# A change to a kernel

A Trainium2 kernel in Tile for eight cores. Each change is traced through the code before it is run; then its result is given, and at the end why.

## The reference

~~~python
import numpy as np
import jax
import jax.numpy as jnp
def _softmax(x, axis=-1):
    return jax.nn.softmax(x, axis=axis)
def _gelu(x):
    return jax.nn.gelu(x, approximate=True)
def _silu(x):
    return jax.nn.silu(x)
def _sigmoid(x):
    return jax.nn.sigmoid(x)
def _layernorm(x, axis=-1, eps=1e-5):
    m = jnp.mean(x, axis=axis, keepdims=True)
    v = jnp.var(x, axis=axis, keepdims=True)
    return (x - m) / jnp.sqrt(v + eps)
def _scatter_add(tgt, idx, src, axis=0):
    return tgt.at[idx].add(src)
def _segment_sum(src, seg, n):
    return jax.ops.segment_sum(src, seg, n)
kernel_name = 'mk_adj_preln_d2_adj_128_8f1b4a'
def setup_float32(seed: int = 0):
    np.random.seed(seed)
    _w = jnp.asarray
    def _rec_inputs():
        import jax
        import jax.numpy as jnp
        _gk = jax.random.key(0)
        x = 7.22e-05 + 1 * jax.random.normal(jax.random.fold_in(_gk, 1), (16, 1024, 128), jnp.float32)
        _a = jax.random.bernoulli(jax.random.fold_in(_gk, 2), 0.015625, (1024, 1024))
        _a = jnp.logical_or(_a, jnp.eye(1024, dtype=bool))
        _af = _a.astype(jnp.float32)
        _af = _af * jax.random.uniform(jax.random.fold_in(_gk, 3), (1024, 1024), jnp.float32, 0.05, 1)
        adj = _af
        return x, adj
    x, adj = _rec_inputs()
    def _L0_gnn_setup():
        import jax, jax.numpy as jnp
        import numpy as np
        B, N, C_IN, C_OUT = (8, 8192, 128, 128)
        key = jax.random.key(0)
        k1, k2, k3, k4 = jax.random.split(key, 4)
        stdv = 1.0 / np.sqrt(C_OUT)
        X = jax.random.normal(k1, (B, N, C_IN), dtype=jnp.float32)
        adj = jax.random.uniform(k2, (N, N), dtype=jnp.float32)
        weight = jax.random.uniform(k3, (C_IN, C_OUT), minval=-stdv, maxval=stdv, dtype=jnp.float32)
        bias = jax.random.uniform(k4, (C_OUT,), minval=-stdv, maxval=stdv, dtype=jnp.float32)
        return {'X': X, 'adj': adj, 'weight': weight, 'bias': bias}
    _L0_gnn_all = _L0_gnn_setup()
    _L0_gnn_in = {k: v for k, v in _L0_gnn_all.items() if k in ('weight', 'bias', )}
    del _L0_gnn_all
    def _L1_gnn_setup():
        import jax, jax.numpy as jnp
        import numpy as np
        B, N, D = (32, 1024, 128)
        TIME_STEP = 5
        key = jax.random.key(0)
        ks = jax.random.split(key, 12)
        s2 = 1.0 / np.sqrt(2 * D)
        s1 = 1.0 / np.sqrt(D)
        return {'input': jax.random.normal(ks[0], (B, N, D), jnp.float32), 'in_matrix': jax.random.uniform(ks[1], (N, N), jnp.float32), 'out_matrix': jax.random.uniform(ks[2], (N, N), jnp.float32), 'w3_w': jax.random.normal(ks[3], (D, 2 * D), jnp.float32) * s2, 'w3_b': jnp.zeros((D,), jnp.float32), 'u3_w': jax.random.normal(ks[4], (D, D), jnp.float32) * s1, 'u3_b': jnp.zeros((D,), jnp.float32), 'w4_w': jax.random.normal(ks[5], (D, 2 * D), jnp.float32) * s2, 'w4_b': jnp.zeros((D,), jnp.float32), 'w5_w': jax.random.normal(ks[6], (D, 2 * D), jnp.float32) * s2, 'w5_b': jnp.zeros((D,), jnp.float32), 'u5_w': jax.random.normal(ks[7], (D, D), jnp.float32) * s1, 'u5_b': jnp.zeros((D,), jnp.float32), 'time_step': TIME_STEP}
    _L1_gnn_all = _L1_gnn_setup()
    _L1_gnn_in = {k: v for k, v in _L1_gnn_all.items() if k in ('w3_w', 'w3_b', 'u3_w', 'u3_b', 'w4_w', 'w4_b', 'w5_w', 'w5_b', 'u5_w', 'u5_b', )}
    del _L1_gnn_all
    return {
        "x": x,
        "adj": adj,
        "L0_gnn_weight": _L0_gnn_in["weight"],
        "L0_gnn_bias": _L0_gnn_in["bias"],
        "L1_gnn_w3_w": _L1_gnn_in["w3_w"],
        "L1_gnn_w3_b": _L1_gnn_in["w3_b"],
        "L1_gnn_u3_w": _L1_gnn_in["u3_w"],
        "L1_gnn_u3_b": _L1_gnn_in["u3_b"],
        "L1_gnn_w4_w": _L1_gnn_in["w4_w"],
        "L1_gnn_w4_b": _L1_gnn_in["w4_b"],
        "L1_gnn_w5_w": _L1_gnn_in["w5_w"],
        "L1_gnn_w5_b": _L1_gnn_in["w5_b"],
        "L1_gnn_u5_w": _L1_gnn_in["u5_w"],
        "L1_gnn_u5_b": _L1_gnn_in["u5_b"],
    }
def reference_float32(x, adj, L0_gnn_weight, L0_gnn_bias, L1_gnn_w3_w, L1_gnn_w3_b, L1_gnn_u3_w, L1_gnn_u3_b, L1_gnn_w4_w, L1_gnn_w4_b, L1_gnn_w5_w, L1_gnn_w5_b, L1_gnn_u5_w, L1_gnn_u5_b):
    import jax
    import jax.numpy as jnp
    def _L0_gnn_ref(X, adj, weight, bias):
        import jax, jax.numpy as jnp
        import numpy as np
        B, N, C_IN, C_OUT = (8, 8192, 128, 128)
        support = jnp.einsum('bnc,co->bno', X, weight)
        out = jnp.einsum('nm,bmo->bno', adj, support)
        return out + bias
    def _L1_gnn_ref(input, in_matrix, out_matrix, w3_w, w3_b, u3_w, u3_b, w4_w, w4_b, w5_w, w5_b, u5_w, u5_b, time_step):
        import jax, jax.numpy as jnp
        import numpy as np
        B, N, D = (32, 1024, 128)
        TIME_STEP = 5
        def step(h, _):
            m_in = jnp.einsum('nm,bmd->bnd', in_matrix, h)
            m_out = jnp.einsum('nm,bmd->bnd', out_matrix, h)
            av = jnp.concatenate([m_in, m_out], axis=-1)
            u3 = h @ u3_w.T + u3_b
            z = jax.nn.sigmoid(av @ w3_w.T + w3_b + u3)
            r = jax.nn.sigmoid(av @ w4_w.T + w4_b + u3)
            hv = jnp.tanh(av @ w5_w.T + w5_b + (r * h @ u5_w.T + u5_b))
            h = (1.0 - z) * h + z * hv
            return (h, None)
        h, _ = jax.lax.scan(step, input, None, length=time_step)
        return h
    h = jnp.maximum(_layernorm(x, axis=-1), 0.0)
    x = x + _L0_gnn_ref(h, adj, L0_gnn_weight, L0_gnn_bias)
    h = jnp.maximum(_layernorm(x, axis=-1), 0.0)
    x = x + _L1_gnn_ref(h, adj, adj, L1_gnn_w3_w, L1_gnn_w3_b, L1_gnn_u3_w, L1_gnn_u3_b, L1_gnn_w4_w, L1_gnn_w4_b, L1_gnn_w5_w, L1_gnn_w5_b, L1_gnn_u5_w, L1_gnn_u5_b, 5)
    return x
_drawn_inputs = setup_float32
def setup_float32(seed=0):
    import zlib
    import numpy as np
    out = dict(_drawn_inputs(seed))
    spreads = {'L1_gnn_w3_b': (0.0, 0.1),
     'L1_gnn_u3_b': (0.0, 0.1),
     'L1_gnn_w4_b': (0.0, 0.8),
     'L1_gnn_w5_b': (0.0, 0.1),
     'L1_gnn_u5_b': (0.0, 0.1)}
    factors = {}
    for name, (base, spread) in spreads.items():
        noise = np.random.default_rng([zlib.crc32(name.encode()), seed]).standard_normal(out[name].shape)
        drawn = base * np.exp(spread * noise) if base else spread * noise
        out[name] = jnp.asarray(drawn.astype(out[name].dtype))
    for name, factor in factors.items():
        out[name] = (out[name] * factor).astype(out[name].dtype)
    return out
def setup_inputs():
    return {k: jnp.asarray(v).astype(jnp.bfloat16) for k, v in setup_float32(0).items()}
def reference(**inputs):
    out = reference_float32(**{k: v.astype(jnp.float32) for k, v in inputs.items()})
    return jax.tree.map(lambda v: v.astype(jnp.bfloat16), out)
~~~

## The kernel

This version passes the check below.

~~~python
from contextlib import ExitStack
from concourse import bass, mybir
from concourse.libnrt import ArmIdentity
from concourse.masks import make_identity
from concourse.kernels.custom_comms.operand import get_peer_info
BF = mybir.dt.bfloat16
F16 = mybir.dt.float16
F32 = mybir.dt.float32
ACT = mybir.ActivationFunctionType
ALU = mybir.AluOpType
EPS = 1e-5
N, D, NB, NT, NH = 1024, 128, 2, 8, 2
HN = N // NH
STEPS = 5
CORES = 8
ARMS = 128
def input_shard_spec():
    return {"x": (("core_a", "core_b", "hbm"), None, None)}
def kernel(tc, ins, outs):
    nc = tc.nc
    x, adj, out = ins["x"][:, :, :], ins["adj"][:, :], outs[0][:, :, :]
    with ExitStack() as es:
        cst = es.enter_context(tc.tile_pool(name="cst", bufs=1))
        wk = es.enter_context(tc.tile_pool(name="wk", bufs=3))
        ps = es.enter_context(tc.tile_pool(name="ps", bufs=2, space=bass.MemoryType.PSUM))
        ident = cst.tile([128, 128], BF, name="ident")
        make_identity(nc, ident[:])
        identh = cst.tile([128, 128], F16, name="identh")
        nc.gpsimd.tensor_copy(identh[:], ident[:])
        nhalf = cst.tile([128, NT], F32, name="nhalf")
        nc.gpsimd.memset(nhalf[:], -0.5)
        xs = [cst.tile([128, NT, D], BF, name=f"xs{b}") for b in range(NB)]
        adjn = [cst.tile([128, N], BF, name=f"adjn{t}") for t in range(NT)]
        adj_v = adj.rearrange("(p t) m -> p t m", t=NT)
        def load_x(eng, b):
            eng.dma_start(out=xs[b][:], in_=x[b].rearrange("(p t) d -> p t d", t=NT))
        load_x(nc.sync, 0)
        nc.scalar.dma_start(out=adjn[0][:], in_=adj_v[:, 0, :])
        nc.sync.dma_start(out=adjn[1][:], in_=adj_v[:, 1, :])
        load_x(nc.scalar, 1)
        for t in range(2, NT):
            (nc.sync if t % 2 == 0 else nc.scalar).dma_start(out=adjn[t][:], in_=adj_v[:, t, :])
        w0 = cst.tile([128, D], BF, name="w0")
        w3 = cst.tile([128, 2 * D], BF, name="w3")
        w4 = cst.tile([128, 2 * D], BF, name="w4")
        w5 = cst.tile([128, 2 * D], BF, name="w5")
        u3 = cst.tile([128, D], BF, name="u3")
        u5 = cst.tile([128, D], BF, name="u5")
        b0 = cst.tile([128, D], BF, name="b0")
        bias = cst.tile([128, 5], BF, name="bias")
        nc.sync.dma_start(out=b0[:], in_=ins["L0_gnn_bias"][:].rearrange("(a d) -> a d", a=1).broadcast_to([128, D]))
        for t, n in ((w0, "L0_gnn_weight"), (w4, "L1_gnn_w4_w"), (w3, "L1_gnn_w3_w"), (w5, "L1_gnn_w5_w"),
                     (u3, "L1_gnn_u3_w"), (u5, "L1_gnn_u5_w")):
            nc.sync.dma_start(out=t[:], in_=ins[n][:, :])
        for i, n in enumerate(("w3_b", "w4_b", "w5_b", "u3_b", "u5_b")):
            nc.sync.dma_start(out=bias[:, i:i + 1], in_=ins["L1_gnn_" + n][:].rearrange("(d a) -> d a", a=1))
        def ln_stats(src, n):
            st = wk.tile([128, n, 6], F32, name=f"st{n}")
            mv = wk.tile([128, n, 2], F32, name=f"mv{n}")
            ve = wk.tile([128, n], F32, name=f"ve{n}")
            rs = wk.tile([128, n], F32, name=f"rs{n}")
            nm = wk.tile([128, n], F32, name=f"nm{n}")
            for t in range(n):
                nc.vector.bn_stats(out=st[:, t, :], in_=src[:, t, :])
                nc.vector.bn_aggr(out=mv[:, t, :], in_=st[:, t, :])
            nc.vector.tensor_scalar_add(ve[:], mv[:, :, 1], EPS)
            nc.gpsimd.tensor_tensor(out=rs[:], in0=ve[:], in1=nhalf[:, :n], op=ALU.pow)
            nc.vector.scalar_tensor_tensor(out=nm[:], in0=mv[:, :, 0], scalar=-1.0, in1=rs[:], op0=ALU.mult, op1=ALU.mult)
            return rs, nm
        def norm_act(dst, src, rs, nm, t):
            nc.scalar.activation(out=dst, in_=src, func=ACT.Relu, bias=nm[:, t:t + 1], scale=rs[:, t:t + 1])
        def norm_ts(eng, dst, src, rs, nm, t):
            eng.tensor_scalar(dst, src, rs[:, t:t + 1], nm[:, t:t + 1], op0=ALU.mult, op1=ALU.add)
        h0 = [cst.tile([128, NT, D], BF, name=f"h0{b}") for b in range(NB)]
        for b in range(NB):
            rs, nm = ln_stats(xs[b], NT)
            eng = nc.vector if b == 0 else nc.gpsimd
            for t in range(4):
                norm_act(h0[b][:, t], xs[b][:, t], rs, nm, t)
            for t in range(4, NT):
                norm_ts(eng, h0[b][:, t], xs[b][:, t], rs, nm, t)
            eng.tensor_scalar_max(h0[b][:, 4:NT], h0[b][:, 4:NT], 0.0)
        adjT = [cst.tile([128, NT, 512], BF, name=f"adjT{hf}") for hf in range(NH)]
        for tn in range(NT):
            v = adjn[tn][:].rearrange("p (q t) -> p t q", t=NT)
            p = ps.tile([128, NT, 128], BF, name="T")
            for j in range(NT):
                nc.tensor.transpose(p[:, j], v[:, j], ident[:])
            d = adjT[tn // 4][:, :, (tn % 4) * 128:(tn % 4 + 1) * 128]
            if tn % 4 == 3:
                nc.scalar.copy(d, p[:])
            else:
                nc.vector.tensor_copy(d, p[:])
        xb = [cst.tile([128, NT, D], F32, name=f"xb{b}") for b in range(NB)]
        for b in range(NB):
            for t in range(NT):
                nc.gpsimd.tensor_add(xb[b][:, t], xs[b][:, t], b0[:])
        wT = {}
        w3s = cst.tile([128, D], F32, name="w3s")
        w4s = cst.tile([128, D], F32, name="w4s")
        wb = cst.tile([128, 5, D], F16, name="wb")
        nc.gpsimd.tensor_add(w3s[:], w3[:, 0:D], w3[:, D:2 * D])
        nc.gpsimd.tensor_add(w4s[:], w4[:, 0:D], w4[:, D:2 * D])
        nc.gpsimd.tensor_copy(wb[:, 0], w4s[:])
        nc.gpsimd.tensor_sub(wb[:, 1], w3s[:], w4s[:])
        nc.gpsimd.tensor_add(wb[:, 2], w5[:, 0:D], w5[:, D:2 * D])
        for i, (n, s, dt, idn) in enumerate((("w4", wb[:, 0], F16, identh), ("wd", wb[:, 1], F16, identh),
                                             ("w5", wb[:, 2], F16, identh), ("u3", u3[:], BF, ident), ("u5", u5[:], BF, ident))):
            p = ps.tile([128, 128], dt, name="T")
            nc.tensor.transpose(p[:], s, idn[:])
            wT[n] = cst.tile([128, 128], dt, name="wT" + n)
            nc.scalar.copy(wT[n][:], p[:])
        bz = cst.tile([128, 3], F32, name="bz")
        nc.gpsimd.tensor_add(bz[:, 0:1], bias[:, 0:1], bias[:, 3:4])
        nc.gpsimd.tensor_add(bz[:, 1:2], bias[:, 1:2], bias[:, 3:4])
        nc.gpsimd.tensor_add(bz[:, 2:3], bias[:, 2:3], bias[:, 4:5])
        def prop(hn, hf):
            m = ps.tile([128, HN], F32, name="M")
            for t in range(NT):
                nc.tensor.matmul(m[:], lhsT=hn[t // 4][:, t % 4, :], rhs=adjT[hf][:, t, :], start=(t == 0), stop=(t == NT - 1))
            mT = wk.tile([128, HN], BF, name="mT")
            nc.vector.tensor_copy(mT[:], m[:])
            return mT
        x1 = [[cst.tile([128, 4, D], F32, name=f"x1_{b}{hf}") for hf in range(NH)] for b in range(NB)]
        hN = [[[cst.tile([128, 4, D], F16, name=f"hN{i}{b}{hf}") for hf in range(NH)] for b in range(NB)] for i in range(2)]
        hT = [[cst.tile([128, HN], F16, name=f"hT{b}{hf}") for hf in range(NH)] for b in range(NB)]
        for b in range(NB):
            for hf in range(NH):
                mT = prop([h0[b][:, 0:4], h0[b][:, 4:8]], hf)
                p = ps.tile([128, 4, 128], F32, name="G")
                for j in range(4):
                    nc.tensor.matmul(p[:, j], lhsT=mT[:, j * 128:(j + 1) * 128], rhs=w0[:], start=True, stop=True)
                nc.vector.tensor_add(x1[b][hf][:], p[:], xb[b][:, hf * 4:hf * 4 + 4])
                rs, nm = ln_stats(x1[b][hf], 4)
                for t in range(4):
                    norm_act(hN[0][b][hf][:, t], x1[b][hf][:, t], rs, nm, t)
                p = ps.tile([128, 4, 128], F16, name="T")
                for j in range(4):
                    nc.tensor.transpose(p[:, j], hN[0][b][hf][:, j], identh[:])
                nc.vector.tensor_copy(hT[b][hf][:], p[:].rearrange("p a b -> p (a b)"))
        res = [[cst.tile([128, HN], BF, name=f"res{b}{hf}") for hf in range(NH)] for b in range(NB)]
        for s in range(STEPS):
            for b in range(NB):
                for hf in range(NH):
                    mT = prop([t[:] for t in hN[s % 2][b]], hf)
                    h = hT[b][hf][:]
                    G = ps.tile([128, HN], F32, name="G")
                    nc.tensor.matmul(G[:], lhsT=wT["u3"][:], rhs=h, start=True, stop=False)
                    nc.tensor.matmul(G[:], lhsT=wT["w4"][:], rhs=mT[:], start=False, stop=True)
                    r = wk.tile([128, HN], F16, name="r")
                    nc.scalar.activation(out=r[:], in_=G[:], func=ACT.Sigmoid, bias=bz[:, 1:2])
                    rh = wk.tile([128, HN], F16, name="rh")
                    nc.vector.tensor_mul(rh[:], r[:], h)
                    nc.tensor.matmul(G[:], lhsT=wT["wd"][:], rhs=mT[:], start=False, stop=True, skip_group_check=True)
                    z = wk.tile([128, HN], F16, name="z")
                    nc.scalar.activation(out=z[:], in_=G[:], func=ACT.Sigmoid, bias=bz[:, 0:1])
                    C = ps.tile([128, HN], F32, name="C")
                    nc.tensor.matmul(C[:], lhsT=wT["w5"][:], rhs=mT[:], start=True, stop=False)
                    nc.tensor.matmul(C[:], lhsT=wT["u5"][:], rhs=rh[:], start=False, stop=True)
                    hv = wk.tile([128, HN], F16, name="hv")
                    nc.scalar.activation(out=hv[:], in_=C[:], func=ACT.Tanh, bias=bz[:, 2:3])
                    df = wk.tile([128, HN], F16, name="df")
                    nc.vector.tensor_sub(df[:], hv[:], h)
                    nc.vector.tensor_mul(df[:], df[:], z[:])
                    nc.vector.tensor_add(h, df[:], h)
                    p = ps.tile([128, 4, 128], F16, name="T")
                    for j in range(4):
                        nc.tensor.transpose(p[:, j], hT[b][hf][:, j * 128:(j + 1) * 128], identh[:])
                    if s < STEPS - 1:
                        nc.vector.tensor_copy(hN[(s + 1) % 2][b][hf][:], p[:])
                    else:
                        nc.vector.tensor_add(res[b][hf][:].rearrange("p (t d) -> p t d", d=D), p[:], x1[b][hf][:])
        pa_of = {}
        for k in range(ARMS):
            a = ArmIdentity(k, n=ARMS)
            pa_of[a.logical] = a.pa
        every = [[cst.tile([128, CORES, HN], BF, name=f"every{b}{hf}") for hf in range(NH)] for b in range(NB)]
        out_v = out.rearrange("(r b) (p h f) d -> b h p r (f d)", b=NB, h=NH, f=4)
        with tc.collective(replica_groups=[list(range(CORES))], sems=4,
                           shared_outs=[every[b][hf][:] for b in range(NB) for hf in range(NH)]) as cc:
            for b in range(NB):
                for hf in range(NH):
                    sem = cc.sems[b * NH + hf]
                    for arm in tc.SwitchCoreId([mybir.EngineType.Pool, mybir.EngineType.SP], n=ARMS):
                        rank = arm.logical % CORES
                        root = pa_of[arm.logical - rank]
                        if rank:
                            peer = get_peer_info(arm.pa, root)
                            cc.remote_dma(every[b][hf][:, rank, :], res[b][hf][:], remote_sem=sem, pid=peer.peer_pid,
                                          routing_id=peer.peer_routing_id, dma_engine_mask=peer.peer_dma_mask)
                        else:
                            total = 0
                            cc.wait_entry_barrier(synchronizes=[])
                            for k in range(1, CORES):
                                total += bin(get_peer_info(pa_of[arm.logical + k], root).peer_dma_mask).count("1")
                            cc.wait_inc(sem, total, acquire=[every[b][hf][:]])
                            nc.sync.dma_start(out=out_v[b, hf, :, 0, :], in_=res[b][hf][:])
                            nc.sync.dma_start(out=out_v[b, hf, :, 1:, :], in_=every[b][hf][:, 1:, :])
~~~

## The check

Each version is built for the chip and then run in the instruction-level simulator with its race detector on. The run must end, and the outputs must be finite and agree with the reference within bounds. A version can fail by a data race, a semaphore race, a deadlock, NaN or inf, wrong values, a read of memory that it has not written, or a refusal by the build. The simulator fills memory that was never written with NaN and refuses most reads of bytes that still belong to an earlier tile. Tile gives a tile its slot at its first write; tiles of one tag take their slots in the order in which the code first writes them, while other ready work may be reordered; a deadlock over slots is found when the kernel is built.

## Change 1, to the kernel above

~~~diff
--- before.py
+++ after.py
@@ -8,6 +8,7 @@
 F32 = mybir.dt.float32
 ACT = mybir.ActivationFunctionType
 ALU = mybir.AluOpType
+ENG = mybir.EngineType
 EPS = 1e-5
 N, D, NB, NT, NH = 1024, 128, 2, 8, 2
 HN = N // NH
@@ -19,27 +20,16 @@
 def kernel(tc, ins, outs):
     nc = tc.nc
     x, adj, out = ins["x"][:, :, :], ins["adj"][:, :], outs[0][:, :, :]
+    pe, dve, act, pool, sp = nc.tensor, nc.vector, nc.scalar, nc.gpsimd, nc.sync
     with ExitStack() as es:
         cst = es.enter_context(tc.tile_pool(name="cst", bufs=1))
         wk = es.enter_context(tc.tile_pool(name="wk", bufs=3))
-        ps = es.enter_context(tc.tile_pool(name="ps", bufs=2, space=bass.MemoryType.PSUM))
-        ident = cst.tile([128, 128], BF, name="ident")
-        make_identity(nc, ident[:])
-        identh = cst.tile([128, 128], F16, name="identh")
-        nc.gpsimd.tensor_copy(identh[:], ident[:])
-        nhalf = cst.tile([128, NT], F32, name="nhalf")
-        nc.gpsimd.memset(nhalf[:], -0.5)
+        ps = es.enter_context(tc.tile_pool(name="ps", bufs=1, space=bass.MemoryType.PSUM))
+        es.enter_context(tc.manual_schedule(engines={ENG.PE, ENG.DVE, ENG.Activation, ENG.Pool, ENG.SP}))
         xs = [cst.tile([128, NT, D], BF, name=f"xs{b}") for b in range(NB)]
         adjn = [cst.tile([128, N], BF, name=f"adjn{t}") for t in range(NT)]
         adj_v = adj.rearrange("(p t) m -> p t m", t=NT)
-        def load_x(eng, b):
-            eng.dma_start(out=xs[b][:], in_=x[b].rearrange("(p t) d -> p t d", t=NT))
-        load_x(nc.sync, 0)
-        nc.scalar.dma_start(out=adjn[0][:], in_=adj_v[:, 0, :])
-        nc.sync.dma_start(out=adjn[1][:], in_=adj_v[:, 1, :])
-        load_x(nc.scalar, 1)
-        for t in range(2, NT):
-            (nc.sync if t % 2 == 0 else nc.scalar).dma_start(out=adjn[t][:], in_=adj_v[:, t, :])
+        x_v = x.rearrange("b (p t) d -> b p t d", t=NT)
         w0 = cst.tile([128, D], BF, name="w0")
         w3 = cst.tile([128, 2 * D], BF, name="w3")
         w4 = cst.tile([128, 2 * D], BF, name="w4")
@@ -48,151 +38,418 @@
         u5 = cst.tile([128, D], BF, name="u5")
         b0 = cst.tile([128, D], BF, name="b0")
         bias = cst.tile([128, 5], BF, name="bias")
-        nc.sync.dma_start(out=b0[:], in_=ins["L0_gnn_bias"][:].rearrange("(a d) -> a d", a=1).broadcast_to([128, D]))
+        sp.dma_start(out=xs[0][:, 0:4], in_=x_v[0, :, 0:4])
+        sp.dma_start(out=xs[0][:, 4:8], in_=x_v[0, :, 4:8])
+        for t in range(4):
+            sp.dma_start(out=adjn[t][:], in_=adj_v[:, t, :])
+        sp.dma_start(out=xs[1][:], in_=x_v[1])
+        for t in range(4, NT):
+            sp.dma_start(out=adjn[t][:], in_=adj_v[:, t, :])
+        sp.dma_start(out=b0[:], in_=ins["L0_gnn_bias"][:].rearrange("(a d) -> a d", a=1).broadcast_to([128, D]))
         for t, n in ((w0, "L0_gnn_weight"), (w4, "L1_gnn_w4_w"), (w3, "L1_gnn_w3_w"), (w5, "L1_gnn_w5_w"),
                      (u3, "L1_gnn_u3_w"), (u5, "L1_gnn_u5_w")):
-            nc.sync.dma_start(out=t[:], in_=ins[n][:, :])
+            sp.dma_start(out=t[:], in_=ins[n][:, :])
         for i, n in enumerate(("w3_b", "w4_b", "w5_b", "u3_b", "u5_b")):
-            nc.sync.dma_start(out=bias[:, i:i + 1], in_=ins["L1_gnn_" + n][:].rearrange("(d a) -> d a", a=1))
-        def ln_stats(src, n):
-            st = wk.tile([128, n, 6], F32, name=f"st{n}")
-            mv = wk.tile([128, n, 2], F32, name=f"mv{n}")
-            ve = wk.tile([128, n], F32, name=f"ve{n}")
-            rs = wk.tile([128, n], F32, name=f"rs{n}")
-            nm = wk.tile([128, n], F32, name=f"nm{n}")
-            for t in range(n):
-                nc.vector.bn_stats(out=st[:, t, :], in_=src[:, t, :])
-                nc.vector.bn_aggr(out=mv[:, t, :], in_=st[:, t, :])
-            nc.vector.tensor_scalar_add(ve[:], mv[:, :, 1], EPS)
-            nc.gpsimd.tensor_tensor(out=rs[:], in0=ve[:], in1=nhalf[:, :n], op=ALU.pow)
-            nc.vector.scalar_tensor_tensor(out=nm[:], in0=mv[:, :, 0], scalar=-1.0, in1=rs[:], op0=ALU.mult, op1=ALU.mult)
-            return rs, nm
-        def norm_act(dst, src, rs, nm, t):
-            nc.scalar.activation(out=dst, in_=src, func=ACT.Relu, bias=nm[:, t:t + 1], scale=rs[:, t:t + 1])
-        def norm_ts(eng, dst, src, rs, nm, t):
-            eng.tensor_scalar(dst, src, rs[:, t:t + 1], nm[:, t:t + 1], op0=ALU.mult, op1=ALU.add)
-        h0 = [cst.tile([128, NT, D], BF, name=f"h0{b}") for b in range(NB)]
-        for b in range(NB):
-            rs, nm = ln_stats(xs[b], NT)
-            eng = nc.vector if b == 0 else nc.gpsimd
-            for t in range(4):
-                norm_act(h0[b][:, t], xs[b][:, t], rs, nm, t)
-            for t in range(4, NT):
-                norm_ts(eng, h0[b][:, t], xs[b][:, t], rs, nm, t)
-            eng.tensor_scalar_max(h0[b][:, 4:NT], h0[b][:, 4:NT], 0.0)
-        adjT = [cst.tile([128, NT, 512], BF, name=f"adjT{hf}") for hf in range(NH)]
-        for tn in range(NT):
+            sp.dma_start(out=bias[:, i:i + 1], in_=ins["L1_gnn_" + n][:].rearrange("(d a) -> d a", a=1))
+        eps = cst.tile([128, 1], F32, name="eps")
+        warm = cst.tile([128, 1], F32, name="warm")
+        dve.memset(eps[:], EPS)
+        act.activation(out=warm[:], in_=eps[:], func=ACT.Sqrt)
+        ident = cst.tile([128, 128], BF, name="ident")
+        make_identity(nc, ident[:])
+        identh = cst.tile([128, 128], F16, name="identh")
+        pool.tensor_copy(identh[:], ident[:])
+        class LN:
+            def __init__(self, src, dst, n):
+                self.src, self.dst, self.n = src, dst, n
+                self.st = wk.tile([128, n, 6], F32, name=f"st{n}")
+                self.mv = wk.tile([128, n, 2], F32, name=f"mv{n}")
+                self.sd = wk.tile([128, n], F32, name=f"sd{n}")
+                self.rs = wk.tile([128, n], F32, name=f"rs{n}")
+                self.nm = wk.tile([128, n], F32, name=f"nm{n}")
+            def stats(self, ts):
+                for t in ts:
+                    dve.bn_stats(out=self.st[:, t, :], in_=self.src[:, t, :])
+                for t in ts:
+                    dve.bn_aggr(out=self.mv[:, t, :], in_=self.st[:, t, :])
+            def sqrt(self):
+                act.activation(out=self.sd[:], in_=self.mv[:, :, 1], func=ACT.Sqrt, bias=eps[:])
+            def coef(self):
+                dve.reciprocal(self.rs[:], self.sd[:])
+                dve.scalar_tensor_tensor(out=self.nm[:], in0=self.mv[:, :, 0], scalar=-1.0, in1=self.rs[:],
+                                         op0=ALU.mult, op1=ALU.mult)
+            def norm_act(self, ts):
+                for t in ts:
+                    act.activation(out=self.dst[:, t], in_=self.src[:, t], func=ACT.Relu,
+                                   bias=self.nm[:, t:t + 1], scale=self.rs[:, t:t + 1])
+            def norm_ts(self, eng, ts):
+                for t in ts:
+                    eng.tensor_scalar(self.dst[:, t], self.src[:, t], self.rs[:, t:t + 1], self.nm[:, t:t + 1],
+                                      op0=ALU.mult, op1=ALU.add)
+            def relu(self, a, b):
+                dve.tensor_scalar_max(self.dst[:, a:b], self.dst[:, a:b], 0.0)
+        adjT = [cst.tile([128, NT, HN], BF, name=f"adjT{hf}") for hf in range(NH)]
+        tp = {}
+        def adj_t(tn):
             v = adjn[tn][:].rearrange("p (q t) -> p t q", t=NT)
-            p = ps.tile([128, NT, 128], BF, name="T")
+            tp[tn] = ps.tile([128, NT, 128], BF, name=f"tp{tn}", tag=("T0", "T1", "C0", "C1")[tn % 4])
             for j in range(NT):
-                nc.tensor.transpose(p[:, j], v[:, j], ident[:])
+                pe.transpose(tp[tn][:, j], v[:, j], ident[:])
+        def adj_c(tn, eng):
             d = adjT[tn // 4][:, :, (tn % 4) * 128:(tn % 4 + 1) * 128]
-            if tn % 4 == 3:
-                nc.scalar.copy(d, p[:])
+            if eng is act:
+                act.copy(d, tp[tn][:])
             else:
-                nc.vector.tensor_copy(d, p[:])
+                dve.tensor_copy(d, tp[tn][:])
+        M, G, C, T = {}, {}, {}, {}
+        mTs = {}
+        def prop(hn, b, c, ks, tag, lo=None, w=HN):
+            lo = c * HN if lo is None else lo
+            if (b, c) not in M:
+                M[b, c] = ps.tile([128, w], F32, name=f"M{b}{c}", tag=tag)
+            for k in ks:
+                pe.matmul(M[b, c][:], lhsT=hn(k), rhs=adjT[lo // HN][:, k, lo % HN:lo % HN + w], start=(k == 0), stop=(k == NT - 1))
+        def m_copy(eng, b, c, w=HN):
+            mTs[b, c] = wk.tile([128, w], BF, name=f"mT{w}")
+            if eng is act:
+                act.copy(mTs[b, c][:], M.pop((b, c))[:])
+            else:
+                dve.tensor_copy(mTs[b, c][:], M.pop((b, c))[:])
+        h0 = [cst.tile([128, NT, D], F16, name=f"h0{b}") for b in range(NB)]
         xb = [cst.tile([128, NT, D], F32, name=f"xb{b}") for b in range(NB)]
-        for b in range(NB):
-            for t in range(NT):
-                nc.gpsimd.tensor_add(xb[b][:, t], xs[b][:, t], b0[:])
+        ln = [LN(xs[b], h0[b], NT) for b in range(NB)]
+        h0k = [lambda k, b=b: h0[b][:, k] for b in range(NB)]
+        ln[0].stats(range(0, 4))
+        ln[0].stats(range(4, 8))
+        adj_t(0)
+        adj_c(0, act)
+        ln[0].sqrt()
+        adj_t(1)
+        adj_c(1, dve)
+        ln[0].coef()
+        ln[0].norm_act(range(0, 4))
+        ln[0].norm_ts(pool, (6, 7))
+        ln[0].norm_ts(dve, (4, 5))
+        adj_t(2)
+        adj_c(2, dve)
+        adj_t(3)
+        ln[0].relu(4, 8)
+        adj_c(3, dve)
+        prop(h0k[0], 0, 0, range(0, 4), "M0")
+        ln[1].stats(range(0, 4))
+        adj_t(4)
+        adj_c(4, act)
+        ln[1].stats(range(4, 8))
+        prop(h0k[0], 0, 0, range(4, 8), "M0")
+        adj_t(5)
+        ln[1].sqrt()
+        adj_c(5, dve)
+        ln[1].coef()
+        m_copy(act, 0, 0)
+        adj_t(6)
+        adj_c(6, dve)
+        ln[1].norm_ts(pool, range(4, 8))
+        adj_t(7)
+        adj_c(7, dve)
+        ln[1].norm_act(range(0, 4))
+        ln[1].relu(4, 8)
+        x1 = [[cst.tile([128, 4, D], F32, name=f"x1_{b}{hf}") for hf in range(NH)] for b in range(NB)]
+        hN = [[cst.tile([128, 4, D], F16, name=f"hN{b}{hf}") for hf in range(NH)] for b in range(NB)]
+        hT = [[cst.tile([128, HN], F16, name=f"hT{b}{hf}") for hf in range(NH)] for b in range(NB)]
+        Wp = {}
+        def w0_mm(b, hf):
+            Wp[b, hf] = ps.tile([128, 4, D], F32, name=f"Wp{b}{hf}", tag=f"G{hf}")
+            mT = mTs.pop((b, hf))
+            for j in range(4):
+                pe.matmul(Wp[b, hf][:, j], lhsT=mT[:, j * 128:(j + 1) * 128], rhs=w0[:], start=True, stop=True)
+        ln2 = {}
+        def x1_add(b, hf):
+            dve.tensor_add(x1[b][hf][:], Wp[b, hf][:], xb[b][:, hf * 4:hf * 4 + 4])
+            l = ln2[b, hf] = LN(x1[b][hf], hN[b][hf], 4)
+            l.stats(range(4))
+            l.sqrt()
+            l.coef()
+            l.norm_act(range(4))
+        def to_hT_pe(b, hf):
+            T[b, hf] = ps.tile([128, 4, 128], F16, name=f"Ta{b}{hf}", tag=f"T{hf}")
+            for j in range(4):
+                pe.transpose(T[b, hf][:, j], hN[b][hf][:, j], identh[:])
+        def to_hT_copy(b, hf):
+            dve.tensor_copy(hT[b][hf][:], T.pop((b, hf))[:].rearrange("p a b -> p (a b)"))
         wT = {}
+        wb = cst.tile([128, 3, D], F16, name="wb")
         w3s = cst.tile([128, D], F32, name="w3s")
         w4s = cst.tile([128, D], F32, name="w4s")
-        wb = cst.tile([128, 5, D], F16, name="wb")
-        nc.gpsimd.tensor_add(w3s[:], w3[:, 0:D], w3[:, D:2 * D])
-        nc.gpsimd.tensor_add(w4s[:], w4[:, 0:D], w4[:, D:2 * D])
-        nc.gpsimd.tensor_copy(wb[:, 0], w4s[:])
-        nc.gpsimd.tensor_sub(wb[:, 1], w3s[:], w4s[:])
-        nc.gpsimd.tensor_add(wb[:, 2], w5[:, 0:D], w5[:, D:2 * D])
-        for i, (n, s, dt, idn) in enumerate((("w4", wb[:, 0], F16, identh), ("wd", wb[:, 1], F16, identh),
-                                             ("w5", wb[:, 2], F16, identh), ("u3", u3[:], BF, ident), ("u5", u5[:], BF, ident))):
-            p = ps.tile([128, 128], dt, name="T")
-            nc.tensor.transpose(p[:], s, idn[:])
-            wT[n] = cst.tile([128, 128], dt, name="wT" + n)
-            nc.scalar.copy(wT[n][:], p[:])
         bz = cst.tile([128, 3], F32, name="bz")
-        nc.gpsimd.tensor_add(bz[:, 0:1], bias[:, 0:1], bias[:, 3:4])
-        nc.gpsimd.tensor_add(bz[:, 1:2], bias[:, 1:2], bias[:, 3:4])
-        nc.gpsimd.tensor_add(bz[:, 2:3], bias[:, 2:3], bias[:, 4:5])
-        def prop(hn, hf):
-            m = ps.tile([128, HN], F32, name="M")
-            for t in range(NT):
-                nc.tensor.matmul(m[:], lhsT=hn[t // 4][:, t % 4, :], rhs=adjT[hf][:, t, :], start=(t == 0), stop=(t == NT - 1))
-            mT = wk.tile([128, HN], BF, name="mT")
-            nc.vector.tensor_copy(mT[:], m[:])
-            return mT
-        x1 = [[cst.tile([128, 4, D], F32, name=f"x1_{b}{hf}") for hf in range(NH)] for b in range(NB)]
-        hN = [[[cst.tile([128, 4, D], F16, name=f"hN{i}{b}{hf}") for hf in range(NH)] for b in range(NB)] for i in range(2)]
-        hT = [[cst.tile([128, HN], F16, name=f"hT{b}{hf}") for hf in range(NH)] for b in range(NB)]
-        for b in range(NB):
-            for hf in range(NH):
-                mT = prop([h0[b][:, 0:4], h0[b][:, 4:8]], hf)
-                p = ps.tile([128, 4, 128], F32, name="G")
-                for j in range(4):
-                    nc.tensor.matmul(p[:, j], lhsT=mT[:, j * 128:(j + 1) * 128], rhs=w0[:], start=True, stop=True)
-                nc.vector.tensor_add(x1[b][hf][:], p[:], xb[b][:, hf * 4:hf * 4 + 4])
-                rs, nm = ln_stats(x1[b][hf], 4)
-                for t in range(4):
-                    norm_act(hN[0][b][hf][:, t], x1[b][hf][:, t], rs, nm, t)
-                p = ps.tile([128, 4, 128], F16, name="T")
-                for j in range(4):
-                    nc.tensor.transpose(p[:, j], hN[0][b][hf][:, j], identh[:])
-                nc.vector.tensor_copy(hT[b][hf][:], p[:].rearrange("p a b -> p (a b)"))
-        res = [[cst.tile([128, HN], BF, name=f"res{b}{hf}") for hf in range(NH)] for b in range(NB)]
+        def xb_pool(b, hf):
+            pool.tensor_add(xb[b][:, hf * 4:hf * 4 + 4], xs[b][:, hf * 4:hf * 4 + 4],
+                            b0[:].rearrange("p (a d) -> p a d", a=1).broadcast_to([128, 4, D]))
+        def w_pool():
+            pool.tensor_add(w4s[:], w4[:, 0:D], w4[:, D:2 * D])
+            pool.tensor_add(w3s[:], w3[:, 0:D], w3[:, D:2 * D])
+            pool.tensor_copy(wb[:, 0], w4s[:])
+            pool.tensor_sub(wb[:, 1], w3s[:], w4s[:])
+            pool.tensor_add(wb[:, 2], w5[:, 0:D], w5[:, D:2 * D])
+            pool.tensor_add(bz[:, 0:1], bias[:, 0:1], bias[:, 3:4])
+            pool.tensor_add(bz[:, 1:2], bias[:, 1:2], bias[:, 3:4])
+            pool.tensor_add(bz[:, 2:3], bias[:, 2:3], bias[:, 4:5])
+        def w_pe():
+            ph = ps.tile([128, 3, 128], F16, name="wph", tag="C0")
+            pb = ps.tile([128, 2, 128], BF, name="wpb", tag="C1")
+            for i in range(3):
+                pe.transpose(ph[:, i], wb[:, i], identh[:])
+            for i, u in enumerate((u3, u5)):
+                pe.transpose(pb[:, i], u[:], ident[:])
+            wh = cst.tile([128, 3, 128], F16, name="wh")
+            ub = cst.tile([128, 2, 128], BF, name="ub")
+            act.copy(wh[:], ph[:])
+            act.copy(ub[:], pb[:])
+            for i, n in enumerate(("w4", "wd", "w5")):
+                wT[n] = wh[:, i]
+            wT["u3"], wT["u5"] = ub[:, 0], ub[:, 1]
+        xb_pool(0, 0)
+        prop(h0k[0], 0, 1, range(0, 4), "M1")
+        w0_mm(0, 0)
+        xb_pool(0, 1)
+        x1_add(0, 0)
+        prop(h0k[0], 0, 1, range(4, 8), "M1")
+        m_copy(act, 0, 1)
+        xb_pool(1, 0)
+        w_pool()
+        prop(h0k[1], 1, 0, range(0, 4), "M0")
+        w0_mm(0, 1)
+        x1_add(0, 1)
+        prop(h0k[1], 1, 0, range(4, 8), "M0")
+        m_copy(act, 1, 0)
+        xb_pool(1, 1)
+        prop(h0k[1], 1, 1, range(0, 4), "M1")
+        w0_mm(1, 0)
+        to_hT_pe(0, 0)
+        to_hT_copy(0, 0)
+        x1_add(1, 0)
+        prop(h0k[1], 1, 1, range(4, 8), "M1")
+        m_copy(act, 1, 1)
+        w_pe()
+        class Unit:
+            def __init__(self, b, c, lo=None, w=HN, tags=None):
+                self.b, self.c, self.w = b, c, w
+                self.lo = c * HN if lo is None else lo
+                self.tags = tags or (f"M{c}", f"G{c}", f"C{c}", f"T{c}")
+                o = self.lo % HN
+                self.h = hT[b][self.lo // HN][:, o:o + w]
+            def wt(self, n, dt=F16):
+                return wk.tile([128, self.w], dt, name=f"{n}{self.w}")
+            def prop(self, ks):
+                prop(lambda k: hN[self.b][k // 4][:, k % 4], self.b, self.c, ks, self.tags[0], self.lo, self.w)
+            def mc(self, eng=None):
+                m_copy(eng or dve, self.b, self.c, self.w)
+                self.mT = mTs.pop((self.b, self.c))
+            def gu(self):
+                self.G = ps.tile([128, self.w], F32, name=f"G{self.b}{self.c}", tag=self.tags[1])
+                pe.matmul(self.G[:], lhsT=wT["u3"], rhs=self.h, start=True, stop=False)
+            def g4(self):
+                pe.matmul(self.G[:], lhsT=wT["w4"], rhs=self.mT[:], start=False, stop=True)
+            def c5(self):
+                self.C = ps.tile([128, self.w], F32, name=f"C{self.b}{self.c}", tag=self.tags[2])
+                pe.matmul(self.C[:], lhsT=wT["w5"], rhs=self.mT[:], start=True, stop=False)
+            def r(self):
+                self.rt = self.wt("r")
+                act.activation(out=self.rt[:], in_=self.G[:], func=ACT.Sigmoid, bias=bz[:, 1:2])
+            def rh(self):
+                self.rht = self.wt("rh")
+                dve.tensor_mul(self.rht[:], self.rt[:], self.h)
+            def cu(self):
+                pe.matmul(self.C[:], lhsT=wT["u5"], rhs=self.rht[:], start=False, stop=True)
+            def gd(self):
+                pe.matmul(self.G[:], lhsT=wT["wd"], rhs=self.mT[:], start=False, stop=True, skip_group_check=True)
+            def th(self):
+                self.hv = self.wt("hv")
+                act.activation(out=self.hv[:], in_=self.C[:], func=ACT.Tanh, bias=bz[:, 2:3])
+            def z(self):
+                self.zt = self.wt("z")
+                act.activation(out=self.zt[:], in_=self.G[:], func=ACT.Sigmoid, bias=bz[:, 0:1])
+            def sub(self):
+                self.df = self.wt("df")
+                dve.tensor_sub(self.df[:], self.hv[:], self.h)
+            def upd(self):
+                dve.tensor_mul(self.df[:], self.df[:], self.zt[:])
+                dve.tensor_add(self.h, self.df[:], self.h)
+            def t(self):
+                nt = self.w // 128
+                self.T = ps.tile([128, nt, 128], F16, name=f"T{self.b}{self.c}", tag=self.tags[3])
+                for j in range(nt):
+                    pe.transpose(self.T[:, j], self.h[:, j * 128:(j + 1) * 128], identh[:])
+            def hc(self):
+                dve.tensor_copy(hN[self.b][self.c][:], self.T[:])
+            def keep(self):
+                self.a = self.wt("a")
+                dve.tensor_mul(self.a[:], self.zt[:], self.h)
+                dve.tensor_sub(self.a[:], self.h, self.a[:])
+            def zhv(self):
+                dve.tensor_mul(self.hv[:], self.zt[:], self.hv[:])
+            def t_sum(self):
+                nt = self.w // 128
+                self.T = ps.tile([128, nt, 128], F32, name=f"Ts{self.b}{self.c}", tag=self.tags[3])
+                for j in range(nt):
+                    sl = slice(j * 128, (j + 1) * 128)
+                    pe.matmul(self.T[:, j], lhsT=self.a[:, sl], rhs=identh[:], start=True, stop=False)
+                    pe.matmul(self.T[:, j], lhsT=self.hv[:, sl], rhs=identh[:], start=False, stop=True)
+            def fin(self):
+                nt, t0 = self.w // 128, self.lo // 128
+                self.res = cst.tile([128, self.w], BF, name=f"res{self.b}{self.c}")
+                dve.tensor_add(self.res[:].rearrange("p (t d) -> p t d", d=D), self.T[:],
+                               x1[self.b][t0 // 4][:, t0 % 4:t0 % 4 + nt])
+        def gates(u0, u1, prev=None):
+            if prev:
+                prev[0].t()
+            u0.gu()
+            u0.g4()
+            u1.gu()
+            if prev:
+                prev[1].t()
+            u0.c5()
+            u1.g4()
+            u1.c5()
+        LO, HI = range(0, 4), range(4, 8)
+        prev = None
         for s in range(STEPS):
             for b in range(NB):
-                for hf in range(NH):
-                    mT = prop([t[:] for t in hN[s % 2][b]], hf)
-                    h = hT[b][hf][:]
-                    G = ps.tile([128, HN], F32, name="G")
-                    nc.tensor.matmul(G[:], lhsT=wT["u3"][:], rhs=h, start=True, stop=False)
-                    nc.tensor.matmul(G[:], lhsT=wT["w4"][:], rhs=mT[:], start=False, stop=True)
-                    r = wk.tile([128, HN], F16, name="r")
-                    nc.scalar.activation(out=r[:], in_=G[:], func=ACT.Sigmoid, bias=bz[:, 1:2])
-                    rh = wk.tile([128, HN], F16, name="rh")
-                    nc.vector.tensor_mul(rh[:], r[:], h)
-                    nc.tensor.matmul(G[:], lhsT=wT["wd"][:], rhs=mT[:], start=False, stop=True, skip_group_check=True)
-                    z = wk.tile([128, HN], F16, name="z")
-                    nc.scalar.activation(out=z[:], in_=G[:], func=ACT.Sigmoid, bias=bz[:, 0:1])
-                    C = ps.tile([128, HN], F32, name="C")
-                    nc.tensor.matmul(C[:], lhsT=wT["w5"][:], rhs=mT[:], start=True, stop=False)
-                    nc.tensor.matmul(C[:], lhsT=wT["u5"][:], rhs=rh[:], start=False, stop=True)
-                    hv = wk.tile([128, HN], F16, name="hv")
-                    nc.scalar.activation(out=hv[:], in_=C[:], func=ACT.Tanh, bias=bz[:, 2:3])
-                    df = wk.tile([128, HN], F16, name="df")
-                    nc.vector.tensor_sub(df[:], hv[:], h)
-                    nc.vector.tensor_mul(df[:], df[:], z[:])
-                    nc.vector.tensor_add(h, df[:], h)
-                    p = ps.tile([128, 4, 128], F16, name="T")
-                    for j in range(4):
-                        nc.tensor.transpose(p[:, j], hT[b][hf][:, j * 128:(j + 1) * 128], identh[:])
-                    if s < STEPS - 1:
-                        nc.vector.tensor_copy(hN[(s + 1) % 2][b][hf][:], p[:])
-                    else:
-                        nc.vector.tensor_add(res[b][hf][:].rearrange("p (t d) -> p t d", d=D), p[:], x1[b][hf][:])
+                if s == STEPS - 1 and b == NB - 1:
+                    break
+                u0, u1 = Unit(b, 0), Unit(b, 1)
+                u0.prop(LO)
+                u1.prop(LO)
+                if prev:
+                    for p in prev:
+                        p.cu()
+                        p.gd()
+                        p.th()
+                        p.z()
+                elif b == 0:
+                    w0_mm(1, 1)
+                    to_hT_pe(0, 1)
+                    to_hT_copy(0, 1)
+                    x1_add(1, 1)
+                u0.prop(HI)
+                if prev:
+                    prev[0].sub()
+                    prev[0].upd()
+                u0.mc()
+                u1.prop(HI)
+                if prev:
+                    prev[1].sub()
+                    prev[1].upd()
+                u1.mc()
+                gates(u0, u1, prev)
+                u0.r()
+                u1.r()
+                if prev:
+                    prev[0].hc()
+                u0.rh()
+                if prev:
+                    prev[1].hc()
+                elif b == 0:
+                    to_hT_pe(1, 0)
+                    to_hT_copy(1, 0)
+                    to_hT_pe(1, 1)
+                    to_hT_copy(1, 1)
+                u1.rh()
+                prev = (u0, u1)
         pa_of = {}
         for k in range(ARMS):
             a = ArmIdentity(k, n=ARMS)
             pa_of[a.logical] = a.pa
-        every = [[cst.tile([128, CORES, HN], BF, name=f"every{b}{hf}") for hf in range(NH)] for b in range(NB)]
-        out_v = out.rearrange("(r b) (p h f) d -> b h p r (f d)", b=NB, h=NH, f=4)
-        with tc.collective(replica_groups=[list(range(CORES))], sems=4,
-                           shared_outs=[every[b][hf][:] for b in range(NB) for hf in range(NH)]) as cc:
-            for b in range(NB):
-                for hf in range(NH):
-                    sem = cc.sems[b * NH + hf]
-                    for arm in tc.SwitchCoreId([mybir.EngineType.Pool, mybir.EngineType.SP], n=ARMS):
-                        rank = arm.logical % CORES
-                        root = pa_of[arm.logical - rank]
-                        if rank:
-                            peer = get_peer_info(arm.pa, root)
-                            cc.remote_dma(every[b][hf][:, rank, :], res[b][hf][:], remote_sem=sem, pid=peer.peer_pid,
-                                          routing_id=peer.peer_routing_id, dma_engine_mask=peer.peer_dma_mask)
-                        else:
-                            total = 0
-                            cc.wait_entry_barrier(synchronizes=[])
-                            for k in range(1, CORES):
-                                total += bin(get_peer_info(pa_of[arm.logical + k], root).peer_dma_mask).count("1")
-                            cc.wait_inc(sem, total, acquire=[every[b][hf][:]])
-                            nc.sync.dma_start(out=out_v[b, hf, :, 0, :], in_=res[b][hf][:])
-                            nc.sync.dma_start(out=out_v[b, hf, :, 1:, :], in_=every[b][hf][:, 1:, :])
+        out_v = out.rearrange("(r b) (p t) d -> b p r (t d)", b=NB, t=NT)
+        pieces = [(0, 0, 0, HN), (0, 1, HN, HN), (1, 0, 0, HN), (1, 2, HN, HN // 2), (1, 3, HN + HN // 2, HN // 2)]
+        every = [cst.tile([128, CORES, p[3]], BF, name=f"every{i}") for i, p in enumerate(pieces)]
+        cc = es.enter_context(tc.collective(replica_groups=[list(range(CORES))], sems=len(pieces),
+                                            shared_outs=[e[:] for e in every]))
+        def gather(i, u):
+            b, _, lo, w = pieces[i]
+            sem = cc.sems[i]
+            for arm in tc.SwitchCoreId([ENG.Pool, ENG.SP], n=ARMS):
+                rank = arm.logical % CORES
+                root = pa_of[arm.logical - rank]
+                if rank:
+                    peer = get_peer_info(arm.pa, root)
+                    cc.remote_dma(every[i][:, rank, :], u.res[:], remote_sem=sem, pid=peer.peer_pid,
+                                  routing_id=peer.peer_routing_id, dma_engine_mask=peer.peer_dma_mask)
+                else:
+                    if i == 0:
+                        cc.wait_entry_barrier(synchronizes=[])
+                    total = sum(bin(get_peer_info(pa_of[arm.logical + k], root).peer_dma_mask).count("1") for k in range(1, CORES))
+                    cc.wait_inc(sem, total, acquire=[every[i][:]])
+                    sp.dma_start(out=out_v[b, :, 0, lo:lo + w], in_=u.res[:])
+                    sp.dma_start(out=out_v[b, :, 1:, lo:lo + w], in_=every[i][:, 1:, :])
+        a0, a1 = prev
+        u0 = Unit(1, 0)
+        q2 = Unit(1, 2, HN, HN // 2, ("M1", "G1", "C1", "T1"))
+        q3 = Unit(1, 3, HN + HN // 2, HN // 2, ("M0", "M1", "M0", "T0"))
+        u0.prop(range(0, 6))
+        a0.cu()
+        a0.gd()
+        a0.th()
+        a0.z()
+        u0.prop(range(6, 8))
+        u0.mc()
+        a1.cu()
+        a1.gd()
+        a1.th()
+        a1.z()
+        q2.prop(range(0, 8))
+        a0.sub()
+        a0.upd()
+        q2.mc()
+        u0.gu()
+        u0.g4()
+        u0.c5()
+        u0.r()
+        a0.t()
+        a1.sub()
+        a1.upd()
+        u0.rh()
+        a0.fin()
+        gather(0, a0)
+        q2.gu()
+        q2.g4()
+        q2.c5()
+        q2.r()
+        q3.prop(range(0, 4))
+        a1.t()
+        u0.gd()
+        u0.cu()
+        q2.rh()
+        u0.z()
+        u0.th()
+        a1.fin()
+        gather(1, a1)
+        q3.prop(range(4, 8))
+        q3.mc()
+        q2.gd()
+        q2.cu()
+        q2.z()
+        q2.th()
+        q3.gu()
+        q3.g4()
+        q3.c5()
+        q3.r()
+        u0.keep()
+        u0.zhv()
+        u0.t_sum()
+        q3.rh()
+        q3.gd()
+        q3.cu()
+        q3.z()
+        q3.th()
+        u0.fin()
+        gather(2, u0)
+        q2.keep()
+        q2.zhv()
+        q2.t_sum()
+        q3.keep()
+        q2.fin()
+        gather(3, q2)
+        q3.zhv()
+        q3.t_sum()
+        q3.fin()
+        gather(4, q3)
~~~

### Trace

1. Hunks in order.
   - `ENG` and the short engine names are added. `ps` goes from `bufs=2` to `bufs=1`, and `manual_schedule` is entered over five engines.
   - Loads move to SP alone, and x is viewed through `x_v`.
   - `nhalf` and pow give way to `eps`, ACT Sqrt and `dve.reciprocal`. The LN code becomes a class, and `h0` becomes F16.
   - PSUM tags become T0, T1, C0, C1, M0, M1, G0 and G1.
   - `hN` loses its two-step double buffer.
   - The step loop becomes a software pipeline over `Unit`, and the last unit is split in 512 + 256 + 256 columns.
   - The last step uses `keep`, `zhv` and `t_sum`.
   - The gather becomes five pieces on five semaphores, with the collective held on `es`.

2. PSUM space. Eight tags at one slot each, and the largest tile is `[128, NT, 128]` BF = 2048 bytes, or 512 F32 = 2048 bytes. That is eight banks of 2 KiB, exactly the eight that the Trainium skill's PSUM page gives. SBUF: `every` totals 3·8192 + 2·4096 = 32 KiB, as before; other growth is small.

3. Can fixed order on every engine deadlock over slots? It cannot if each slot's last reader stands earlier in the code than the next first write of that tag.
   - T0: tp0 is read by `adj_c(0, act)` before `adj_t(4)`; tp4 by `adj_c(4, act)` before `to_hT_pe(0, 0)`; then `to_hT_pe(1, 0)`, copied at once; then `prev[0].t()` in group (0,1), read by `hc` before the next.
   - T1: tp1, tp5, Ta01, Ta11, then the units, in the same pattern.
   - C0: tp2, tp6, `wph` (`act.copy(wh...)`), then `u0.c5`.
   - C1: tp3, tp7, `wpb`, then `u1.c5`.
   - G0: Wp00, Wp10, each read in `x1_add`, then units. G1: Wp01, then Wp11, which `x1_add(1, 1)` reads in group (0,0) before `u1.gu`.

   All readers precede.

4. Middle trip, group (s=1, b=0) with prev = (0,1). `u0.prop(LO)` opens M0, whose former tile was read by prev's `mc`. `prev.cu/gd/th/z` then finish C0, G0, C1 and G1, and `gates` opens G0 only afterwards. The wk tags hold three slots: mT512 has prev's two, last read by `gd`, before the new `u0.mc`. rh512 has two until `cu`; r512 is read by `rh` in the same group; hv of prev ends at `sub` and z at `upd`. At most two or three are live, and releases stand first.

5. Last units. `q3` uses `("M0", "M1", "M0", "T0")`. Its M takes M0 after `u0.mc`; G takes M1 after `q2.mc`; C takes M0 after `q3.mc` has read its own M. The code has `q3.mc()`, then `q3.gu()`, then `q3.c5()`, so this holds. `u0.t_sum` takes T0 after `a0.fin`; `q3.t_sum` takes T0 after `u0.fin`, which stands above `gather(2, u0)`. `q2.t_sum` takes T1 after `a1.fin`. No cycle appears.

6. Accumulation bits. Per the PSUM page, `first_mm` clears the whole bank for the quadrants. G0 gets start at `gu`, then `g4`, then `gd`, with nothing else in G0 between; q2 has G1 and q3 has M1. C0 gets `c5`, then `cu`, with nothing else opened. Two M groups interleave, but in M0 and M1. In `t_sum`, slice j is started and stopped before slice j+1 starts, so clearing bits loses no pending sum. `gd` with `start=False` adds to u3 + w4, giving u3 + w3, since `wd` = w3s − w4s.

7. Single `hN`: can `hc` overwrite a slice still being multiplied? `prev[0].hc()` writes `hN[prev.b]` while the current group reads the other batch. prev's own props stand earlier on PE, and Tile tracks the dependency. Each group (s, b) therefore reads the h written for step s. For s=4, b=1 the loop breaks, yet group (4,0) ran `hc` for (3,1), so the tail's `u0.prop(range(0, 6))` reads the right `hN[1]`.

8. First writers for s=0. `u0.prop(LO)` reads `hN[0][0]` from `x1_add(0, 0)`. HI reads `hN[0][1]` from `x1_add(0, 1)`, and both stand before the loop. `u0.gu` reads `hT[0][0]`, copied before the loop; `u1.gu` reads `hT[0][1]`, copied in the `elif b == 0` branch ahead of `gates`. That branch runs only while `prev` is None. `hT[1]` is copied after `gates` and used in group (0,1). `wT` comes from `w_pe()` before the loop, and `bz` and `wb` from `w_pool()` before that. `xb_pool(1, 1)` precedes `x1_add(1, 1)`.

9. LN numerics. sd = Sqrt(var + eps), rs = 1/sd and nm = −mean·rs give the same function. The ScalarE page's warning concerns Rsqrt; Sqrt with VectorE's reciprocal is its own suggestion. `eps` is written by `dve.memset` first. For b=0, tiles 6, 7 come from pool and 4, 5 from dve, and `relu(4, 8)` covers all four; for b=1 pool writes 4..7, likewise covered.

10. Operands. Pool touches only SBUF: `xb_pool`, `w_pool`, `norm_ts`. `fin` and `tensor_copy` take one PSUM input each. Transposes keep output dtype equal to input dtype (F16 with identh, BF with ident). `t_sum` is an F16 matmul into F32. The `b0` broadcast is a step-0 read along a free dimension.

11. Final algebra: a = h − z·h, hv ← z·hv, so the transposed sum is (1−z)h + z·hv. q2: lo=512, `hT[1][1][:, 0:256]`, `adjT[1][:, k, 0:256]`, x1 tiles 0:2. q3: lo=768, offset 256, x1 tiles 2:4. Output column lo = t·128 under `(t d)` with row p·8+t, matching the input's `(p t)`.

12. Gather. Each piece has its own `cc.sems[i]`, its own `every[i]`, and a total for that piece alone, so increments of one piece cannot meet another's wait. Pool and SP have no compute after `gather(0, a0)`, so a root waiting there cannot stop PE, ACT or DVE from producing later `res`. `wait_entry_barrier` is now called only for i == 0. Pool and SP keep order across pieces, so later waits come behind it. How the collective signals readiness to senders, and whether it lives inside `manual_schedule`, is decided in unseen builder lines; nothing printed contradicts it. `res` tiles have distinct names, hence distinct slots, so sends in flight are not overwritten.

13. Weighing. No slot cycle, lost accumulation, stale read or illegal operand was found. The riskiest new access is q3's reuse of M0 and M1 for M, G and C, closed by `q3.mc()` and `q2.mc()` standing before `q3.gu()` and `q3.c5()`. The residual risk is the single entry barrier under a manual schedule. The forecast is a pass.

Verdict before the run: it passes the check (chance of passing: 80 in 100).

### Result

The version passed the check.

## Why change 1 passed

A near version gave wrong values:

~~~text
AssertionError: relative error 4.222114e-01 > 2e-2
assert 0.42221142735311956 < 0.02
~~~

From that version to this one:

~~~diff
--- before.py
+++ after.py
@@ -104,5 +104,6 @@
         M, G, C, T = {}, {}, {}, {}
         mTs = {}
-        def prop(hn, b, c, ks, tag, lo=0, w=HN):
+        def prop(hn, b, c, ks, tag, lo=None, w=HN):
+            lo = c * HN if lo is None else lo
             if (b, c) not in M:
                 M[b, c] = ps.tile([128, w], F32, name=f"M{b}{c}", tag=tag)
~~~

The near version broke at the column offset in the new `prop`, which now serves two kinds of caller. `Unit.prop` passes `self.lo` explicitly. The layer-0 calls, such as `prop(h0k[0], 0, 1, range(0, 4), "M1")`, pass no `lo`. The right operand is `adjT[lo // HN][:, k, lo % HN:lo % HN + w]`, so `lo` selects which half of the output nodes is computed.

The line `lo = c * HN if lo is None else lo` gives 512 for `c` = 1, hence `adjT[1]`. With the near version's `lo=0`, both `c` = 1 calls of each batch read `adjT[0]`. M01 and M11 then hold the propagation for nodes of the first half. `w0_mm(b, 1)` and `x1_add(b, 1)` add that to the second half of `xb`, so `x1[b][1]` is wrong. It enters the output through `fin`, and through `hN` and `hT` it feeds all five steps.

Every shape, slot, start flag and semaphore stays legal, so only the comparison can object: `relative error 4.222114e-01 > 2e-2`. The old kernel indexed `adjT[hf]` directly. The deciding rule comes from the code, and the message shows only its effect.

On a chip. No chip run of this version is shown, and a pass in the simulator leaves that open.

The trace in hindsight. The pass was argued mainly by steps 3 to 8, and their slot, bank and first-writer orders agree with the code. Step 11 checks `lo` for q2 and q3 only; no step evaluates `prop` for the layer-0 calls without `lo`, the place where the near version broke.

Step 12 is false in "so later waits come behind it": by default `cc.wait_inc` executes nothing and holds neither Pool nor SP. Root's later accesses to `every[i]`, here the second `sp.dma_start`, wait for the count. Step 12 also rested on unseen builder lines for readiness under `manual_schedule`; the pass settles that doubt for the simulator only.

Two smaller statements are also inexact. Step 1 says that the last step uses `keep`, `zhv` and `t_sum`, but only batch 1 does: `a0` and `a1` still use `sub`, `upd` and `t`. Step 9 calls the code's form the ScalarE page's own suggestion, but that page puts VectorE's reciprocal before the Sqrt, while the code takes Sqrt first; both give the same function.

To carry over. When a rewrite replaces a direct half index by an offset with a default, evaluate the default for each caller that omits it, with the second half's index, and name the operand slice that it reads.
